# A change to a kernel

A Trainium2 kernel in raw Bass for eight cores. Each change is traced through the code before it is run; then its result is given, and at the end why.

## The inputs

From the reference program:

~~~python
kernel_name = 'mk_seq_postln_d1_jaxref_1024_3e93e3'
~~~

The reference program's inputs, by name, type and shape, before any split over the cores:

~~~text
L0_attn_x: float32 [8, 4096, 1024]
L0_attn_u: float32 [1024]
L0_attn_w: float32 [1024]
L0_attn_tmk: float32 [1024]
L0_attn_tmv: float32 [1024]
L0_attn_tmr: float32 [1024]
L0_attn_Wk: float32 [1024, 1024]
L0_attn_Wv: float32 [1024, 1024]
L0_attn_Wr: float32 [1024, 1024]
L0_attn_Wo: float32 [1024, 1024]
L0_attn_bo: float32 [1024]
L0_ffn_Wr: float32 [8, 1024]
L0_ffn_br: float32 [8]
L0_ffn_W1: float32 [8, 4096, 1024]
L0_ffn_b1: float32 [8, 4096]
L0_ffn_W2: float32 [8, 1024, 4096]
L0_ffn_b2: float32 [8, 1024]
L0_ffn_gamma: float32 [1024]
L0_ffn_beta: float32 [1024]
~~~

## The kernel

This version passes the check below. Parts that the changes do not touch are left out, as marked.

~~~python
import numpy as np
import concourse.bass as bass
import concourse.mybir as mybir
from concourse.bass_utils import run_bass_kernel_spmd
from contextlib import ExitStack
F32 = mybir.dt.float32
BF16 = mybir.dt.bfloat16
U32 = mybir.dt.uint32
AF = mybir.ActivationFunctionType
ALU = mybir.AluOpType
AX = mybir.AxisListType
T = 4096
D = 1024
JD = 8
E = 8
F = 4096
JF = 32
LN_EPS = 1e-5
TC = 512
NCH = T // TC
G8 = NCH * JD
B = 256
NB = (2 * T + E * (B - 1)) // B
REG = T
ID_ROWS = (REG * (E - 1) + (NB - E + 1) * B) // 2
NPAIR = JF // 2
SKIP = 1.0e6
WROWS = NPAIR * 128
NU = T // 256
IDW = 16
C_IO8, C_BASE, C_THR, C_IOB = 0, 8, 16, 32
C_OFFW = C_IOB + NB
C_TOK = C_OFFW + NPAIR
C_PID = C_TOK + T // 128
C_MSK = C_PID + 1
C_BR = C_MSK + 3
NCST = C_BR + E
def const_table():
    p = np.arange(128, dtype=np.float32)[:, None]
    one = np.ones((128, 1), np.float32)
    e = np.arange(E, dtype=np.float32)[None]
    thr = 256.0 * np.arange(16, dtype=np.float32)[None]
    thr[0, 0] = -1.0
    cols = [one * e, one * e * REG, one * thr, one * np.arange(NB, dtype=np.float32)[None],
            p + 128.0 * np.arange(NPAIR, dtype=np.float32)[None],
            p + 128.0 * np.arange(T // 128, dtype=np.float32)[None], p,
            (p == np.arange(3, dtype=np.float32)[None]).astype(np.float32)]
    return np.concatenate(cols, 1).astype(np.float32)
MIX_AT = (0, 2, 1, 2, 1, 2, 0, 0)
Z_AT = {2: 0, 4: 1, 6: 2}
def mix_units(j):
    lo = sum(MIX_AT[:j])
    return range(lo, lo + MIX_AT[j])
def dve_names():
    o = ["carry", "eps", "l32", "onesb", "onesf", "cum0", "x0", "idz", "umw", "n2w", "wmu", "wqbo",
         "bh", "bt", "bm", "bl", "bc1", "bc2", "bo3", "S", "rb"]
    def mix(n, j):
        return [f"xd{n}_{j}", f"mk{n}_{j}", f"mv{n}_{j}", f"mr{n}_{j}"]
    def z(n, tt):
        return [f"rt{n}_{tt}", f"z{n}_{tt}_0", f"z{n}_{tt}_1"]
    for j in range(JD):
        o += mix(0, j)
    o += ["xe0"]
    for s in range(NCH + 2):
        n, m = s - 1, s - 2
        for j in range(JD):
# ... lines 67 to 71 left out
            if j == 1:
                if s + 1 < NCH:
                    o += [f"xe{s + 1}"]
                if m >= 0:
                    o += [f"s4_{m}"]
# ... lines 77 to 115 left out
def act_names():
    o = ["sg0", "ra0", "rb0", "ea0", "eb0"]
    for s in range(NCH + 2):
        n, m = s - 1, s - 2
        for j in range(JD):
            g = s * JD + j
            if 1 <= g <= G8:
                o += [f"ln{g - 1}", f"rc{g - 1}"]
            if g + 1 < G8:
                o += [f"{k}{g + 1}" for k in ("ra", "rb", "ea", "eb")]
            if j == 0 and m >= 0:
                o += [f"sq{m}_3"]
            if j == 1 and m >= 0:
                o += [f"lv{m}", f"rs{m}"]
            if j == 4 and m >= 0:
                o += [f"ex{m}"]
            if 3 <= j <= 6 and m >= 0:
                o += [f"xb{m}_{j - 3}", f"x1_{m}_{j - 3}"]
            if j in (3, 5, 7) and 0 <= n < NCH:
                o += [f"sq{n}_{(j - 3) // 2}"]
            if j == 6 and s + 1 < NCH:
                o += [f"sg{s + 1}"]
    for b in range(NB):
        o += [f"h{b}_{jf}" for jf in range(JF)]
    for i in range(NU + 1):
        u, w = i, i - 1
        if u < NU:
            o += [f"A1_{u}_{k}" for k in range(2)]
        if w >= 0:
            o += [f"A4_{w}_{k}" for k in range(2)]
        if u < NU:
            o += [f"A2_{u}_{k}" for k in range(2)]
        if w >= 0:
            o += [f"A5_{w}_{k}" for k in range(2)]
        if u < NU:
            o += [f"A3_{u}_{k}" for k in range(2)]
        if w >= 0:
            o += [f"A6_{w}_{k}" for k in range(2)]
    return o
O_AFTER = {1: 0, 3: 1, 5: 2, 7: 3}
def pe_names():
    o = ["S", "boq", "xq0"]
    for s in range(NCH + 2):
        n, m = s - 1, s - 2
        for j in range(JD):
            g = s * JD + j
            if s < NCH:
                o += [f"k{g}", f"v{g}", f"r{g}"]
            if j == 0 and s + 1 < NCH:
                o += [f"xq{s + 1}"]
            if j == 5 and m >= 0:
                o += [f"rk{m}"]
            if j in O_AFTER and 0 <= n < NCH:
                o += [f"o{n}_{O_AFTER[j]}"]
        if s == 0:
            o += ["G"]
    o += ["tot", "tp0_0", "tp0_1"]
    for b in range(NB):
        o += [f"a{b}_{c}" for c in range(NPAIR)]
        if b + 1 < NB:
            o += [f"tp{b + 1}_0"]
        o += [f"d{b}_{c}" for c in range(NPAIR // 2)]
        if b + 1 < NB:
            o += [f"tp{b + 1}_1"]
        o += [f"d{b}_{c}" for c in range(NPAIR // 2, NPAIR)]
    return o
def values(order):
    t = {n: i + 1 for i, n in enumerate(order)}
    assert len(t) == len(order)
    return t
DVE = values(dve_names())
ACT = values(act_names())
PE = values(pe_names())
class Count:
    def __init__(self, table, sem):
        self.table, self.sem, self.n = table, sem, 0
    def __call__(self, ins, name):
        self.n += 1
        assert self.table[name] == self.n, (name, self.table[name], self.n)
        ins.then_inc(self.sem, 1)
def build():
    nc = bass.Bass("TRN2", target_bir_lowering=False)
    xH = nc.dram_tensor("xH", [128, JD, T], F32, kind="ExternalInput")
    xR = nc.dram_tensor("xR", [T, D], F32, kind="ExternalInput")
    wkH = nc.dram_tensor("wkH", [128, JD, D], F32, kind="ExternalInput")
    wvH = nc.dram_tensor("wvH", [128, JD, D], F32, kind="ExternalInput")
    wrH = nc.dram_tensor("wrH", [128, JD, D], F32, kind="ExternalInput")
    woH = nc.dram_tensor("woH", [128, JD, D], F32, kind="ExternalInput")
    wonH = nc.dram_tensor("wonH", [128, JD, D], F32, kind="ExternalInput")
    w1R = nc.dram_tensor("w1R", [E * WROWS, JD * 256], F32, kind="ExternalInput")
    w2R = nc.dram_tensor("w2R", [E * WROWS, 2 * D], F32, kind="ExternalInput")
    b1R = nc.dram_tensor("b1R", [E * 128, JF], F32, kind="ExternalInput")
    b2R = nc.dram_tensor("b2R", [E, D], F32, kind="ExternalInput")
    vecsH = nc.dram_tensor("vecsH", [128, 6, JD], F32, kind="ExternalInput")
    gbH = nc.dram_tensor("gbH", [128, 2, D], F32, kind="ExternalInput")
    boH = nc.dram_tensor("boH", [3, D], F32, kind="ExternalInput")
    wqH = nc.dram_tensor("wqH", [128, JD, E], F32, kind="ExternalInput")
    cstH = nc.dram_tensor("cstH", [128, NCST], F32, kind="ExternalInput")
    trH = nc.dram_tensor("trH", [128, 2, 128], F32, kind="ExternalInput")
    outH = nc.dram_tensor("outH", [T, D], F32, kind="ExternalOutput")
    idD = nc.dram_tensor("idD", [ID_ROWS, 2 * IDW], U32)
    x1bD = nc.dram_tensor("x1bD", [T, D], BF16)
    x1D = nc.dram_tensor("x1D", [T, D], F32)
    yD = nc.dram_tensor("yD", [NB * B, D], F32)
    with ExitStack() as stk:
        en = stk.enter_context
        regA = en(nc.sbuf_tensor("regA", [128, 16384], F32))
        regB = en(nc.sbuf_tensor("regB", [128, 18488], F32))
        regC = en(nc.sbuf_tensor("regC", [128, 14848], F32))
        cst = en(nc.sbuf_tensor("cst", [128, NCST], F32))
        vecs = en(nc.sbuf_tensor("vecs", [128, 6, JD], F32))
        dvec = en(nc.sbuf_tensor("dvec", [128, 3, JD], F32))
        wq = en(nc.sbuf_tensor("wq", [128, JD, E], F32))
        wqbo = en(nc.sbuf_tensor("wqbo", [128, JD, E], F32))
        gmat = en(nc.sbuf_tensor("gmat", [128, 2, JD, E], BF16))
        onesb = en(nc.sbuf_tensor("onesb", [128, 128], BF16))
        trid = en(nc.sbuf_tensor("trid", [128, 2, 128], BF16))
        bo3 = en(nc.sbuf_tensor("bo3", [3, D], BF16))
        carry = en(nc.sbuf_tensor("carry", [128, JD, 2], F32))
        epsc = en(nc.sbuf_tensor("epsc", [128, 1], F32))
        l32 = en(nc.sbuf_tensor("l32", [128, 1], F32))
        xqt = en(nc.sbuf_tensor("xqt", [128, 4, 4, E], F32))
        rts = en(nc.sbuf_tensor("rts", [128, 4, E], F32))
        srow = en(nc.sbuf_tensor("srow", [128, 2, E], F32))
        sums = en(nc.sbuf_tensor("sums", [128, 2, 4, 2], F32))
        sqs = en(nc.sbuf_tensor("sqs", [128, 2, 4], F32))
        st = en(nc.sbuf_tensor("st", [128, 6, 4], F32))
        lgt = en(nc.sbuf_tensor("lgt", [128, 4, 4, E], F32))
        mxv = en(nc.sbuf_tensor("mxv", [128, 4, 8], F32))
        mxi = en(nc.sbuf_tensor("mxi", [128, 4, 8], U32))
        ixf = en(nc.sbuf_tensor("ixf", [128, 4, 2], F32))
        ind = en(nc.sbuf_tensor("ind", [128, 2, 32, E], F32))
        indb = en(nc.sbuf_tensor("indb", [128, 4, E], BF16))
        cumb = en(nc.sbuf_tensor("cumb", [128, 5, E], BF16))
        wgt = en(nc.sbuf_tensor("wgt", [128, 2, 32], F32))
        rowf = en(nc.sbuf_tensor("rowf", [128, 2, 32], F32))
        rowu = en(nc.sbuf_tensor("rowu", [128, 2, 2, 4], U32))
        tab = en(nc.sbuf_tensor("tab", [128, 8, E], F32))
        idrow = en(nc.sbuf_tensor("idrow", [128, 2, 4, IDW], U32))
        idt = en(nc.sbuf_tensor("idt", [128, 3, 2 * IDW], U32))
        xidx = en(nc.sbuf_tensor("xidx", [128, NB], U32))
        widx = en(nc.sbuf_tensor("widx", [128, NB, NPAIR], U32))
        bidx = en(nc.sbuf_tensor("bidx", [128, 2, NB], U32))
        yidx = en(nc.sbuf_tensor("yidx", [128, 2, 32], U32))
        b1s = en(nc.sbuf_tensor("b1s", [128, JF], F32))
        cst2 = en(nc.sbuf_tensor("cst2", [128, 2, 2, 8], F32))
        psK = en(nc.psum_tensor("psK", [128, 512], F32))
        psV = [en(nc.psum_tensor(f"psV{i}", [128, 512], F32)) for i in range(2)]
        psR = [en(nc.psum_tensor(f"psR{i}", [128, 512], F32)) for i in range(2)]
        psO = [en(nc.psum_tensor(f"psO{i}", [128, 512], F32)) for i in range(2)]
        psM = en(nc.psum_tensor("psM", [128, 512], F32))
        sm_const = en(nc.semaphore("sm_const"))
        sm_w = [en(nc.semaphore(f"sm_proj{i}_loaded")) for i in range(4)]
        sm_wn = en(nc.semaphore("sm_won_loaded"))
        sm_tr = en(nc.semaphore("sm_trid_loaded"))
        sm_x = en(nc.semaphore("sm_x_loaded"))
        sm_xt = [en(nc.semaphore(f"sm_xtok_loaded{i}")) for i in range(2)]
        sm_x1 = en(nc.semaphore("sm_x1_stored"))
        sm_xb = en(nc.semaphore("sm_x1b_stored"))
        sm_idz = en(nc.semaphore("sm_ids_zeroed"))
        sm_id = [en(nc.semaphore(f"sm_ids_gathered{i}")) for i in range(3)]
        sm_sc = [en(nc.semaphore(f"sm_ids_scattered{i}")) for i in range(2)]
        sm_xg = [en(nc.semaphore(f"sm_rows_gathered{i}")) for i in range(2)]
        sm_b1 = en(nc.semaphore("sm_b1_loaded"))
        sm_b2 = en(nc.semaphore("sm_b2_loaded"))
        sm_w1 = [en(nc.semaphore(f"sm_w1_loaded{c}")) for c in range(NPAIR)]
        sm_w2 = [en(nc.semaphore(f"sm_w2_loaded{c}")) for c in range(NPAIR)]
        sm_y = [en(nc.semaphore(f"sm_y_stored{i}")) for i in range(2)]
        sm_gb = en(nc.semaphore("sm_gamma_loaded"))
        sm_cx = [en(nc.semaphore(f"sm_comb_x1_loaded{i}")) for i in range(3)]
        sm_cy = [en(nc.semaphore(f"sm_comb_y_gathered{i}")) for i in range(3)]
        sm_out = [en(nc.semaphore(f"sm_out_stored{i}")) for i in range(3)]
        sm_dve = en(nc.semaphore("sm_dve_step"))
        sm_act = en(nc.semaphore("sm_act_step"))
        sm_pe = en(nc.semaphore("sm_pe_step"))
        sm_pool = en(nc.semaphore("sm_pool_step"))
        blk = en(nc.Block())
        def carve(reg, off, *shape, dt=F32):
            n = int(np.prod(shape))
            if dt == BF16:
                ap = reg.ap()[:, off:off + n // 2].bitcast(BF16)
            else:
                ap = reg.ap()[:, off:off + n]
            if len(shape) > 1:
                dims = " ".join(f"d{i}" for i in range(len(shape)))
                ap = ap.rearrange(f"p ({dims}) -> p {dims}", **{f"d{i}": k for i, k in enumerate(shape)})
            return ap
        wproj = [carve(regA, 4096 * i, JD, D, dt=BF16) for i in range(4)]
        xch = carve(regB, 0, JD, TC + 1)
        oM = JD * (TC + 1)
        kmix = [carve(regB, oM + 2048 * i, JD, TC, dt=BF16) for i in range(2)]
        vmix = [carve(regB, oM + 4096 + 2048 * i, JD, TC, dt=BF16) for i in range(2)]
        rsig = carve(regB, oM + 8192, JD, TC, dt=BF16)
# ... lines 309 to 313 left out
        xtok = [carve(regC, 4096 + 4096 * i, 4, D) for i in range(2)]
        x1bf = carve(regC, 12288, 4, D, dt=BF16)
# ... lines 316 to 345 left out
        V_U, V_W, V_TMK, V_TMV, V_TMR, V_BO = range(6)
        D_UMW, D_N2W, D_WMU = range(3)
        def vcol(i, j):
            return vecs[:, i, j:j + 1]
        def dcol(i, j):
            return dvec[:, i, j:j + 1]
        psMb = psM.ap().bitcast(BF16).rearrange("p (j c) -> p j c", j=JD)
        def rep(ap, *shape):
            return ap.broadcast_to(list(shape))
        def cc_(lo, n):
            return cst[:, lo:lo + n]
        FB1 = [psK, psV[0], psV[1]]
        FB2 = [psR[0], psR[1], psO[0], psO[1]]
        ALL_CONST = 16 * 4
        @blk.sync
        def _(sp):
            sp.dma_start(xch[:, :, 1:TC + 1], xH.ap()[:, :, 0:TC]).then_inc(sm_x, 16)
            sp.dma_start(vecs[:], vecsH.ap()).then_inc(sm_const, 16)
            sp.dma_start(wq[:], wqH.ap()).then_inc(sm_const, 16)
            sp.dma_start(cst[:], cstH.ap()).then_inc(sm_const, 16)
            sp.dma_start(bof[0:3, :], boH.ap()).then_inc(sm_const, 16)
            for s in range(NCH + 2):
                m = s - 2
                if s + 1 < NCH:
                    sp.wait_ge(sm_act, ACT[f"sg{s}"])
                    t0 = (s + 1) * TC
                    sp.dma_start(xch, xH.ap()[:, :, t0 - 1:t0 + TC]).then_inc(sm_x, 16)
                if s == 0:
                    sp.dma_start(won, wonH.ap()).then_inc(sm_wn, 16)
                    sp.wait_ge(sm_dve, DVE["idz"])
                    idflat = idD.ap().rearrange("(p r) k -> p (r k)", p=128)
                    per = 2 * IDW * ID_ROWS // 128
                    for i, lo in enumerate(range(0, per, 2048)):
                        hi = min(per, lo + 2048)
                        sp.dma_start(idflat[:, lo:hi], idz[:, 0:hi - lo].bitcast(U32)).then_inc(sm_idz, 16)
                if m >= 0:
                    for tt in range(4):
                        sp.wait_ge(sm_act, ACT[f"x1_{m}_{tt}"])
                        r0 = m * TC + tt * 128
                        sp.dma_start(x1bD.ap()[r0:r0 + 128, :], x1bf[:, tt, :]).then_inc(sm_xb, 16)
                        sp.dma_start(x1D.ap()[r0:r0 + 128, :], xtok[m % 2][:, tt, :]).then_inc(sm_x1, 16)
                    sp.wait_ge(sm_x1, 64 * (m + 1))
                if s < NCH:
                    if s < 2:
                        sp.wait_ge(sm_pe, PE["G"])
                    sp.dma_start(xtok[s % 2], xR.ap()[s * TC:(s + 1) * TC, :].rearrange("(t p) d -> p t d", p=128)
                                 ).then_inc(sm_xt[s % 2], 16)
            for b in range(NB):
                for h in range(2):
                    sp.wait_ge(sm_dve, DVE[f"yo{b}_{2 * h + 1}"])
                    sp.dma_start(yD.ap()[b * B + h:(b + 1) * B:2, :], ys[b % 2][h]).then_inc(sm_y[b % 2], 16)
            sp.wait_ge(sm_pe, PE[f"d{NB - 1}_{NPAIR - 1}"])
            sp.dma_start(gambet, gbH.ap()).then_inc(sm_gb, 16)
            def load_x1(u):
                sp.dma_start(cbx[u % 3][:, :, 0, :],
                             x1D.ap()[u * 256:(u + 1) * 256, :].rearrange("(h p) d -> p h d", p=128)
                             ).then_inc(sm_cx[u % 3], 16)
# ... lines 403 to 414 left out
        def _(pool):
            pool.wait_ge(sm_x, 16)
            for i, src in enumerate((wkH, wvH, wrH, woH)):
                pool.dma_start(wproj[i], src.ap()).then_inc(sm_w[i], 16)
                if i == 0:
                    pool.dma_start(trid[:], trH.ap()).then_inc(sm_tr, 16)
# ... lines 421 to 423 left out
            def scatter(n):
                pool.wait_ge(sm_dve, DVE[f"td_{n}"])
                for tt in range(4):
                    for k in range(2):
                        pool.indirect_dma_start(
                            ids, bass.IndirectOffsetOnAxis(rowu[:, n % 2, k, tt:tt + 1], 0),
                            idrow[:, n % 2, tt, :], None).then_inc(sm_sc[n % 2], 16)
            def gather_ids(b):
                if b >= 3:
                    pool.wait_ge(sm_xg[(b - 3) % 2], 32 * ((b - 3) // 2 + 1))
                pool.indirect_dma_start(idt[:, b % 3, :], None, idD.ap(),
                                        bass.IndirectOffsetOnAxis(xidx[:, b:b + 1], 0)).then_inc(sm_id[b % 3], 16)
            def gather_x(b):
                pool.wait_ge(sm_id[b % 3], 16 * (b // 3 + 1))
                if b >= 2:
                    pool.wait_ge(sm_pe, PE[f"tp{b - 2}_1"])
                for h in range(2):
                    pool.indirect_dma_start(
                        xg[b % 2][h], None, x1bD.ap(), bass.IndirectOffsetOnAxis(idt[:, b % 3, IDW * h:IDW * h + 1], 0)
                        ).then_inc(sm_xg[b % 2], 16)
            def gather_b1(b):
                if b:
                    pool.wait_ge(sm_act, ACT[f"h{b - 1}_{JF - 1}"])
                pool.indirect_dma_start(
                    b1s[:], None, b1R.ap(), bass.IndirectOffsetOnAxis(bidx[:, 0, b:b + 1], 0),
                    bounds_check=lim_b1, oob_is_err=False).then_inc(sm_b1, 16)
            def gather_b2(b):
                if b:
                    pool.wait_ge(sm_dve, DVE[f"yo{b - 1}_3"])
                pool.indirect_dma_start(
                    b2t, None, b2R.ap(), bass.IndirectOffsetOnAxis(bidx[:, 1, b:b + 1], 0),
                    bounds_check=lim_b2, oob_is_err=False).then_inc(sm_b2, 16)
            def gather_w1(b, c):
                pool.wait_ge(sm_pe, PE[f"a{b - 1}_{c}"])
                pool.indirect_dma_start(
                    w1f[c], None, w1R.ap(),
                    bass.IndirectOffsetOnAxis(widx[:, b, c:c + 1], 0),
                    bounds_check=lim_w, oob_is_err=False).then_inc(sm_w1[c], 16)
            def gather_w2(b, c):
                pool.wait_ge(sm_pe, PE[f"d{b - 1}_{c}"])
                pool.indirect_dma_start(
                    w2f[c], None, w2R.ap(),
                    bass.IndirectOffsetOnAxis(widx[:, b, c:c + 1], 0),
                    bounds_check=lim_w, oob_is_err=False).then_inc(sm_w2[c], 16)
            pool.wait_ge(sm_idz, 48)
            for n in range(NCH - 1):
                scatter(n)
            pool.wait_ge(sm_dve, DVE[f"w{G8 - 1}"])
# ... lines 472 to 474 left out
            scatter(NCH - 1)
            for i in range(2):
# ... lines 477 to 480 left out
            pool.wait_ge(sm_xb, 64 * NCH)
# ... lines 482 to 500 left out
            def gather_y(u):
                for h in range(2):
                    for k in range(2):
                        pool.indirect_dma_start(
                            cb[u % 3][h][1 + k], None, yD.ap(),
                            bass.IndirectOffsetOnAxis(yidx[:, k, 2 * u + h:2 * u + h + 1], 0)
                            ).then_inc(sm_cy[u % 3], 16)
# ... lines 508 to 521 left out
        def _(v):
            done = Count(DVE, sm_dve)
            def own(name):
                v.wait_ge(sm_dve, DVE[name])
# ... lines 526 to 551 left out
            done(v.scalar_tensor_tensor(bo3[:], bog[0:3], cst[0:3, C_MSK + 2:C_MSK + 3], bof[0:3],
                                        ALU.mult, ALU.add), "bo3")
            v.wait_ge(sm_pe, PE["boq"])
            done(v.tensor_copy(srow[:, 0], psM[:, 0:E]), "S")
            done(v.tensor_add(srow[:, 1], psM[:, E:2 * E], cc_(C_BR, E)), "rb")
            def x_logits(n):
                v.wait_ge(sm_pe, PE[f"xq{n}"])
                done(v.tensor_copy(xqt[:, n % 4], psM[:, 0:4 * E].rearrange("p (t e) -> p t e", t=4)), f"xe{n}")
            def mix(n, j):
                if j == 0:
                    v.wait_ge(sm_x, 16 * (n + 1))
                    if n >= 2:
                        v.wait_ge(sm_pe, PE[f"v{8 * (n - 2) + 7}"])
                d = xdb[j % 2]
                xsh = xch[:, j, 0:TC]
                done(v.tensor_sub(d, xch[:, j, 1:TC + 1], xsh), f"xd{n}_{j}")
                own(f"xd{n}_{j}")
                done(v.scalar_tensor_tensor(kmix[n % 2][:, j, :], d, vcol(V_TMK, j), xsh, ALU.mult, ALU.add),
                     f"mk{n}_{j}")
                done(v.scalar_tensor_tensor(vmix[n % 2][:, j, :], d, vcol(V_TMV, j), xsh, ALU.mult, ALU.add),
                     f"mv{n}_{j}")
                if j == 0:
                    v.wait_ge(sm_pe, PE[f"xq{n}"])
                done(v.scalar_tensor_tensor(xsh, d, vcol(V_TMR, j), xsh, ALU.mult, ALU.add), f"mr{n}_{j}")
            def z_tile(n, tt):
                if tt == 0:
                    v.wait_ge(sm_xt[n % 2], 16 * (n // 2 + 1))
                v.wait_ge(sm_pe, PE[f"o{n}_{tt}"])
                done(v.tensor_copy(rts[:, tt], psM[:, 64 + E * tt:64 + E * (tt + 1)]), f"rt{n}_{tt}")
                for h in range(2):
                    xt = xtok[n % 2][:, tt, h * 512:(h + 1) * 512]
                    done(v.scalar_tensor_tensor(xt, psO[h][:], 1.0, xt, ALU.mult, ALU.add,
                                                accum_out=sums[:, n % 2, tt, h:h + 1]), f"z{n}_{tt}_{h}")
            def lohi(ap, lo):
                return ap[:, lo:lo + 1]
            for j in range(JD):
                mix(0, j)
            x_logits(0)
            for s in range(NCH + 2):
                n, m = s - 1, s - 2
                for j in range(JD):
                    g = s * JD + j
                    if j == 0 and s == 1:
                        v.wait_ge(sm_pe, PE["G"])
                        gps = psM[:, 0:64].rearrange("p (j e) -> p j e", j=JD)
                        done(v.tensor_copy(gmat[:, 0], gps), "gh")
# ... lines 598 to 607 left out
                    if j == 1:
                        if s + 1 < NCH:
                            x_logits(s + 1)
                        if m >= 0:
                            v.wait_ge(sm_act, ACT[f"sq{m}_3"])
                            own(f"s3_{m}")
                            done(v.scalar_tensor_tensor(st[:, 3], sqs[:, m % 2], 1.0 / D, st[:, 2],
                                                        ALU.mult, ALU.subtract), f"s4_{m}")
# ... lines 616 to 618 left out
                    if j == 2 and m >= 0:
                        v.wait_ge(sm_act, ACT[f"rs{m}"])
                        rstd = st[:, 4]
                        done(v.scalar_tensor_tensor(st[:, 5], st[:, 1], -1.0, rstd, ALU.mult, ALU.mult), f"s5_{m}")
                        done(v.tensor_add(lgt[:, 0], rts[:], xqt[:, m % 4]), f"l0_{m}")
# ... lines 624 to 711 left out
            def t1(i):
                return tab[:, i, :]
            def row(ap):
                return ap.rearrange("p (b o) -> p b o", o=1)
# ... lines 716 to 767 left out
            def evict_xt(b, i):
                v.wait_ge(sm_pe, PE[f"tp{b}_{i}"])
                done(v.tensor_copy(xT[b % 2][:, :, i * 128:(i + 1) * 128], psMb), f"xt{b}_{i}")
# ... lines 771 to 798 left out
            def cs_(u, k):
                return cst2[:, u % 2, :, k]
            def stats(u, name, a0, a1):
                done(v.tensor_scalar_mul(cs_(u, 2), cs_(u, a0), 1.0 / D), f"{name}_{u}_0")
                own(f"{name}_{u}_0")
                done(v.tensor_mul(cs_(u, 3), cs_(u, 2), cs_(u, 2)), f"{name}_{u}_1")
                own(f"{name}_{u}_1")
                done(v.scalar_tensor_tensor(cs_(u, 3), cs_(u, a1), 1.0 / D, cs_(u, 3), ALU.mult, ALU.subtract),
                     f"{name}_{u}_2")
            for i in range(NU + 1):
# ... lines 809 to 839 left out
                if u < NU:
                    v.wait_ge(sm_act, ACT[f"A2_{u}_1"])
                    done(v.scalar_tensor_tensor(cs_(u, 7), cs_(u, 2), -1.0, cs_(u, 6), ALU.mult, ALU.mult), f"c3_{u}")
                if w >= 0:
                    v.wait_ge(sm_act, ACT[f"A5_{w}_1"])
                    done(v.scalar_tensor_tensor(cs_(w, 7), cs_(w, 2), -1.0, cs_(w, 6), ALU.mult, ALU.mult), f"c6_{w}")
        @blk.scalar
        def _(a):
            done = Count(ACT, sm_act)
            def own(name):
                a.wait_ge(sm_act, ACT[name])
            def sigmoid(n):
                a.wait_ge(sm_dve, DVE[f"mr{n}_7"])
                if n:
                    a.wait_ge(sm_pe, PE[f"r{8 * n - 1}"])
                done(a.activation(rsig, xch[:, :, 0:TC], AF.Sigmoid), f"sg{n}")
            def evict_k(g):
                a.wait_ge(sm_pe, PE[f"k{g}"])
                if g >= 2:
                    a.wait_ge(sm_dve, DVE[f"w{g - 2}"])
                t, j = jt[g % 2], g % 8
                done(a.activation(t[:, 0], psK[:], AF.Relu, bias=dcol(D_WMU, j), scale=-1.0), f"ra{g}")
                done(a.activation(t[:, 1], psK[:], AF.Relu, bias=dcol(D_UMW, j)), f"rb{g}")
                own(f"ra{g}")
                done(a.activation(t[:, 0], t[:, 0], AF.Exp, scale=-1.0), f"ea{g}")
                own(f"rb{g}")
                done(a.activation(t[:, 1], t[:, 1], AF.Exp, bias=dcol(D_N2W, j), scale=-1.0), f"eb{g}")
            def square(n, tt):
                a.wait_ge(sm_dve, DVE[f"z{n}_{tt}_1"])
                if n or tt:
                    own(f"sq{n - (tt == 0)}_{(tt - 1) % 4}")
                done(a.activation(junk, xtok[n % 2][:, tt, :], AF.Square, accum_out=sqs[:, n % 2, tt:tt + 1]),
                     f"sq{n}_{tt}")
            sigmoid(0)
            a.wait_ge(sm_dve, DVE["bo3"])
            evict_k(0)
            for s in range(NCH + 2):
                n, m = s - 1, s - 2
                for j in range(JD):
# ... lines 879 to 885 left out
                    if g + 1 < G8:
                        evict_k(g + 1)
                    if j == 0 and m >= 0:
                        square(m, 3)
                    if j == 1 and m >= 0:
                        a.wait_ge(sm_dve, DVE[f"s4_{m}"])
                        done(a.activation(st[:, 4], st[:, 3], AF.Ln, bias=epsc[:, 0:1]), f"lv{m}")
                        own(f"lv{m}")
# ... lines 894 to 897 left out
                    if 3 <= j <= 6 and m >= 0:
                        tt = j - 3
                        if tt == 0:
                            a.wait_ge(sm_dve, DVE[f"s5_{m}"])
                            if m:
                                a.wait_ge(sm_xb, 64 * m)
                            else:
                                a.wait_ge(sm_idz, 48)
                        z = xtok[m % 2][:, tt, :]
                        done(a.activation(x1bf[:, tt, :], z, AF.Identity, bias=st[:, 5, tt:tt + 1],
                                          scale=st[:, 4, tt:tt + 1]), f"xb{m}_{tt}")
# ... lines 909 to 914 left out
            for b in range(NB):
                a.wait_ge(sm_b1, 16 * (b + 1))
                for jf in range(JF):
                    c, half = jf // 2, jf % 2
                    a.wait_ge(sm_pe, PE[f"a{b}_{c}"])
                    if b == 0 and jf == 0:
                        a.wait_ge(sm_x1, 64 * NCH)
                    done(a.activation(hT[:, jf, :], FB1[c % 3][:, half * B:(half + 1) * B], AF.Relu,
                                      bias=b1s[:, jf:jf + 1]), f"h{b}_{jf}")
            def square2(u, h, col):
                done(a.activation(cb[u % 3][h][1], cb[u % 3][h][2], AF.Square,
                                  accum_out=cst2[:, u % 2, h, col:col + 1]), f"A{1 if col == 1 else 4}_{u}_{h}")
            def rstd(u, name):
                done(a.activation(cst2[:, u % 2, :, 6], cst2[:, u % 2, :, 3], AF.Ln, bias=epsc[:, 0:1]),
                     f"{name}_{u}_0")
                own(f"{name}_{u}_0")
                done(a.activation(cst2[:, u % 2, :, 6], cst2[:, u % 2, :, 6], AF.Exp, scale=-0.5), f"{name}_{u}_1")
            def norm(u, h, name):
                done(a.activation(cb[u % 3][h][1], cb[u % 3][h][2], AF.Identity,
                                  bias=cst2[:, u % 2, h, 7:8], scale=cst2[:, u % 2, h, 6:7]), f"{name}_{u}_{h}")
# ... lines 935 to 959 left out
        def _(t):
# ... lines 961 to 967 left out
            def x_logits(n):
                t.wait_ge(sm_x, 16 * (n + 1))
                for tt in range(4):
                    for j in range(JD):
                        mm = t.matmul(psM[:, E * tt:E * (tt + 1)], xch[:, j, 1 + tt * 128:1 + (tt + 1) * 128],
                                      wq[:, j, :], start=(j == 0), stop=(j == JD - 1))
                done(mm, f"xq{n}")
            def project(out, w, jE, src):
                for i in range(JD):
                    mm = t.matmul(out, w[:, i, jE * 128:(jE + 1) * 128], src[:, i, :], start=(i == 0),
                                  stop=(i == JD - 1))
                return mm
            def o_tile(n, tt):
                ts = slice(tt * 128, (tt + 1) * 128)
                rt = psM[:, 64 + E * tt:64 + E * (tt + 1)]
                for je in range(JD):
                    lhs = wkvr[n % 2][:, je, ts]
                    for h in range(2):
                        t.matmul(psO[h][:], lhs, wproj[3][:, je, h * 512:(h + 1) * 512], start=(je == 0), stop=False)
                    for k in range(2):
                        last = je == JD - 1 and k == 1
                        t.matmul(rt, lhs, gmat[:, k, je, :], start=(je == 0 and k == 0), stop=last)
                for h in range(2):
                    mm = t.matmul(psO[h][:], onesb[0:3, :], bo3[:, h * 512:(h + 1) * 512], start=False, stop=True)
                done(mm, f"o{n}_{tt}")
            t.wait_ge(sm_dve, DVE["rb"])
            x_logits(0)
            for s in range(NCH + 2):
                n, m = s - 1, s - 2
                for j in range(JD):
                    g = s * JD + j
                    if s < NCH:
# ... lines 1000 to 1003 left out
                        if g:
                            t.wait_ge(sm_act, ACT[f"rb{g - 1}"])
                        done(project(psK[:], wproj[0], j, kmix[s % 2]), f"k{g}")
                        if s == 0 and j == 0:
# ... lines 1008 to 1013 left out
                        if j == 0:
                            t.wait_ge(sm_act, ACT[f"sg{s}"])
                        if g >= 2:
                            t.wait_ge(sm_dve, DVE[f"q{g - 2}"])
                        done(project(psR[g % 2][:], wproj[2], j, rsig), f"r{g}")
                    if j == 0 and s + 1 < NCH:
                        if s == 0:
                            t.wait_ge(sm_dve, DVE["xe0"])
                        elif s == 1:
                            t.wait_ge(sm_dve, DVE["gl"])
                        else:
                            t.wait_ge(sm_dve, DVE[f"rt{m}_3"])
                        x_logits(s + 1)
                    if j == 5 and m >= 0:
                        if m == 0:
                            t.wait_ge(sm_tr, 16)
                        t.wait_ge(sm_dve, DVE[f"cu4_{m}"])
                        t.wait_ge(sm_dve, DVE[f"rt{n}_1" if n < NCH else f"rt{m}_3"])
                        rk = psM[:, 128:160]
                        t.matmul(rk, trid[:, 0, :], indb[:].rearrange("p t e -> p (t e)"), start=True, stop=False)
                        done(t.matmul(rk, onesb[:], cumb[:, 0:4].rearrange("p t e -> p (t e)"), start=False, stop=True),
                             f"rk{m}")
                    if j in O_AFTER and 0 <= n < NCH:
                        tt = O_AFTER[j]
                        if tt == 0:
# ... lines 1039 to 1042 left out
                            if s + 1 < NCH:
                                t.wait_ge(sm_dve, DVE[f"xe{s + 1}"])
                            if n:
                                t.wait_ge(sm_dve, DVE[f"z{n - 1}_3_1"])
                        else:
                            t.wait_ge(sm_dve, DVE[f"z{n}_{tt - 1}_1"])
# ... lines 1049 to 1051 left out
                if s == 0:
                    t.wait_ge(sm_wn, 16)
                    t.wait_ge(sm_dve, DVE["xe1"])
# ... lines 1055 to 1061 left out
            def transposes(b, i):
                if i == 0:
                    t.wait_ge(sm_xg[b % 2], 32 * (b // 2 + 1))
                for j in range(JD):
                    mm = t.transpose(psMb[:, j, :], xg[b % 2][i][:, j * 128:(j + 1) * 128], trid[:, 1, :])
                done(mm, f"tp{b}_{i}")
            def down(b, c):
                t.wait_ge(sm_w2[c], 16 * (b + 1))
                t.wait_ge(sm_act, ACT[f"h{b}_{2 * c + 1}"])
                for jf in (2 * c, 2 * c + 1):
                    for h in range(2):
                        for dh in range(2):
                            mm = t.matmul(FB2[2 * h + dh][:], hT[:, jf, h * 128:(h + 1) * 128],
                                          w2s[c][:, jf % 2, dh * 512:(dh + 1) * 512],
                                          start=(jf == 0), stop=(jf == JF - 1))
                done(mm, f"d{b}_{c}")
# ... lines 1078 to 1107 left out
def _prep_shared(inp):
    f32 = np.float32
    def A(k):
        return np.asarray(inp[k], f32)
    def projH(Wm):
        return np.ascontiguousarray(Wm.T.reshape(JD, 128, D).transpose(1, 0, 2))
# ... lines 1114 to 1132 left out
    d["cstH"] = np.ascontiguousarray(
        np.concatenate([const_table(), np.broadcast_to(A("L0_ffn_br")[None], (128, E))], 1))
# ... lines 1135 to 1152 left out
~~~

## The check

Each version is built for the chip and then run in the instruction-level simulator with its race detector on. The run must end, and the outputs must be finite and agree with the reference within bounds. A version can fail by a data race, a semaphore race, a deadlock, NaN or inf, wrong values, a read of memory that it has not written, or a refusal by the build. The simulator fills memory that was never written with NaN and refuses most reads of bytes that still belong to an earlier tile.

## Change 1, to the kernel above

~~~diff
--- before.py
+++ after.py
@@ -34,7 +34,8 @@
 C_PID = C_TOK + T // 128
 C_MSK = C_PID + 1
 C_BR = C_MSK + 3
-NCST = C_BR + E
+C_EYE = C_BR + E
+NCST = C_EYE + E
 def const_table():
     p = np.arange(128, dtype=np.float32)[:, None]
     one = np.ones((128, 1), np.float32)
@@ -60,7 +61,6 @@
         return [f"rt{n}_{tt}", f"z{n}_{tt}_0", f"z{n}_{tt}_1"]
     for j in range(JD):
         o += mix(0, j)
-    o += ["xe0"]
     for s in range(NCH + 2):
         n, m = s - 1, s - 2
         for j in range(JD):
@@ -69,11 +69,8 @@
                 o += ["gh", "gl"]
             if j == 0 and m >= 0:
                 o += z(m, 3) + [f"s1_{m}", f"s2_{m}", f"s3_{m}"]
-            if j == 1:
-                if s + 1 < NCH:
-                    o += [f"xe{s + 1}"]
-                if m >= 0:
-                    o += [f"s4_{m}"]
+            if j == 1 and m >= 0:
+                o += [f"s4_{m}"]
             if s + 1 < NCH:
                 for u in mix_units(j):
                     o += mix(s + 1, u)
@@ -114,15 +111,19 @@
             o += [f"c6_{w}"]
     return o
 def act_names():
-    o = ["sg0", "ra0", "rb0", "ea0", "eb0"]
+    o = ["xv0", "xe0", "sg0", "ra0", "rb0", "ea0", "eb0"]
     for s in range(NCH + 2):
         n, m = s - 1, s - 2
         for j in range(JD):
             g = s * JD + j
             if 1 <= g <= G8:
                 o += [f"ln{g - 1}", f"rc{g - 1}"]
+            if j == 0 and s + 1 < NCH:
+                o += [f"xv{s + 1}"]
             if g + 1 < G8:
                 o += [f"{k}{g + 1}" for k in ("ra", "rb", "ea", "eb")]
+            if j == 0 and s + 1 < NCH:
+                o += [f"xe{s + 1}"]
             if j == 0 and m >= 0:
                 o += [f"sq{m}_3"]
             if j == 1 and m >= 0:
@@ -130,7 +131,7 @@
             if j == 4 and m >= 0:
                 o += [f"ex{m}"]
             if 3 <= j <= 6 and m >= 0:
-                o += [f"xb{m}_{j - 3}", f"x1_{m}_{j - 3}"]
+                o += [f"x1_{m}_{j - 3}"]
             if j in (3, 5, 7) and 0 <= n < NCH:
                 o += [f"sq{n}_{(j - 3) // 2}"]
             if j == 6 and s + 1 < NCH:
@@ -154,7 +155,7 @@
     return o
 O_AFTER = {1: 0, 3: 1, 5: 2, 7: 3}
 def pe_names():
-    o = ["S", "boq", "xq0"]
+    o = ["S", "boq", "xl0", "xq0"]
     for s in range(NCH + 2):
         n, m = s - 1, s - 2
         for j in range(JD):
@@ -162,6 +163,8 @@
             if s < NCH:
                 o += [f"k{g}", f"v{g}", f"r{g}"]
             if j == 0 and s + 1 < NCH:
+                o += [f"xl{s + 1}"]
+            if j == 1 and s + 1 < NCH:
                 o += [f"xq{s + 1}"]
             if j == 5 and m >= 0:
                 o += [f"rk{m}"]
@@ -305,14 +308,13 @@
         oM = JD * (TC + 1)
         kmix = [carve(regB, oM + 2048 * i, JD, TC, dt=BF16) for i in range(2)]
         vmix = [carve(regB, oM + 4096 + 2048 * i, JD, TC, dt=BF16) for i in range(2)]
-        rsig = carve(regB, oM + 8192, JD, TC, dt=BF16)
+        rsig = [carve(regB, oM + 8192, JD, TC, dt=BF16), carve(regC, 12288, JD, TC, dt=BF16)]
         oJ = oM + 8192 + 2048
         jt = [carve(regB, oJ + 3 * TC * i, 3, TC) for i in range(2)]
         oX = oJ + 6 * TC
         xdb = [carve(regB, oX + TC * i, TC) for i in range(2)]
         wkvr = [carve(regC, 2048 * i, JD, TC, dt=BF16) for i in range(2)]
         xtok = [carve(regC, 4096 + 4096 * i, 4, D) for i in range(2)]
-        x1bf = carve(regC, 12288, 4, D, dt=BF16)
         junk = carve(regC, 14336, D, dt=BF16)
         idz = carve(regC, 12288, 2048)
         onesf = carve(regC, 14336, 128)
@@ -345,6 +347,8 @@
         gambet = carve(regB, 12288, 2, D)
         V_U, V_W, V_TMK, V_TMV, V_TMR, V_BO = range(6)
         D_UMW, D_N2W, D_WMU = range(3)
+        xls = widx[:].rearrange("p b c -> p (b c)")[0:E, 0:TC].bitcast(F32)
+        eye = cst[0:E, C_EYE:C_EYE + E]
         def vcol(i, j):
             return vecs[:, i, j:j + 1]
         def dcol(i, j):
@@ -366,11 +370,8 @@
             sp.dma_start(bof[0:3, :], boH.ap()).then_inc(sm_const, 16)
             for s in range(NCH + 2):
                 m = s - 2
-                if s + 1 < NCH:
-                    sp.wait_ge(sm_act, ACT[f"sg{s}"])
-                    t0 = (s + 1) * TC
-                    sp.dma_start(xch, xH.ap()[:, :, t0 - 1:t0 + TC]).then_inc(sm_x, 16)
                 if s == 0:
+                    sp.wait_ge(sm_act, ACT["sg0"])
                     sp.dma_start(won, wonH.ap()).then_inc(sm_wn, 16)
                     sp.wait_ge(sm_dve, DVE["idz"])
                     idflat = idD.ap().rearrange("(p r) k -> p (r k)", p=128)
@@ -382,9 +383,9 @@
                     for tt in range(4):
                         sp.wait_ge(sm_act, ACT[f"x1_{m}_{tt}"])
                         r0 = m * TC + tt * 128
-                        sp.dma_start(x1bD.ap()[r0:r0 + 128, :], x1bf[:, tt, :]).then_inc(sm_xb, 16)
                         sp.dma_start(x1D.ap()[r0:r0 + 128, :], xtok[m % 2][:, tt, :]).then_inc(sm_x1, 16)
                     sp.wait_ge(sm_x1, 64 * (m + 1))
+                    sp.wait_ge(sm_xb, 64 * (m + 1))
                 if s < NCH:
                     if s < 2:
                         sp.wait_ge(sm_pe, PE["G"])
@@ -428,6 +429,11 @@
                         pool.indirect_dma_start(
                             ids, bass.IndirectOffsetOnAxis(rowu[:, n % 2, k, tt:tt + 1], 0),
                             idrow[:, n % 2, tt, :], None).then_inc(sm_sc[n % 2], 16)
+            def store_x1b(n, lo, hi):
+                for tt in range(lo, hi):
+                    pool.wait_ge(sm_act, ACT[f"x1_{n}_{tt}"])
+                    r0 = n * TC + tt * 128
+                    pool.dma_start(x1bD.ap()[r0:r0 + 128, :], xtok[n % 2][:, tt, :]).then_inc(sm_xb, 16)
             def gather_ids(b):
                 if b >= 3:
                     pool.wait_ge(sm_xg[(b - 3) % 2], 32 * ((b - 3) // 2 + 1))
@@ -467,12 +473,16 @@
                     bounds_check=lim_w, oob_is_err=False).then_inc(sm_w2[c], 16)
             pool.wait_ge(sm_idz, 48)
             for n in range(NCH - 1):
+                store_x1b(n, 0, 2)
                 scatter(n)
+                store_x1b(n, 2, 4)
             pool.wait_ge(sm_dve, DVE[f"w{G8 - 1}"])
             for c in range(NPAIR):
                 pool.dma_start(w1f[c], w1R.ap()[c * 128:(c + 1) * 128, :]
                                ).then_inc(sm_w1[c], 16)
+            store_x1b(NCH - 1, 0, 2)
             scatter(NCH - 1)
+            store_x1b(NCH - 1, 2, 4)
             for i in range(2):
                 pool.wait_ge(sm_sc[i], 64 * NCH)
             pool.wait_ge(sm_dve, DVE["tb2u"])
@@ -554,9 +564,6 @@
             v.wait_ge(sm_pe, PE["boq"])
             done(v.tensor_copy(srow[:, 0], psM[:, 0:E]), "S")
             done(v.tensor_add(srow[:, 1], psM[:, E:2 * E], cc_(C_BR, E)), "rb")
-            def x_logits(n):
-                v.wait_ge(sm_pe, PE[f"xq{n}"])
-                done(v.tensor_copy(xqt[:, n % 4], psM[:, 0:4 * E].rearrange("p (t e) -> p t e", t=4)), f"xe{n}")
             def mix(n, j):
                 if j == 0:
                     v.wait_ge(sm_x, 16 * (n + 1))
@@ -571,7 +578,7 @@
                 done(v.scalar_tensor_tensor(vmix[n % 2][:, j, :], d, vcol(V_TMV, j), xsh, ALU.mult, ALU.add),
                      f"mv{n}_{j}")
                 if j == 0:
-                    v.wait_ge(sm_pe, PE[f"xq{n}"])
+                    v.wait_ge(sm_pe, PE[f"xl{n}"])
                 done(v.scalar_tensor_tensor(xsh, d, vcol(V_TMR, j), xsh, ALU.mult, ALU.add), f"mr{n}_{j}")
             def z_tile(n, tt):
                 if tt == 0:
@@ -586,7 +593,6 @@
                 return ap[:, lo:lo + 1]
             for j in range(JD):
                 mix(0, j)
-            x_logits(0)
             for s in range(NCH + 2):
                 n, m = s - 1, s - 2
                 for j in range(JD):
@@ -605,14 +611,11 @@
                         done(v.tensor_scalar_mul(st[:, 1], st[:, 0], 1.0 / D), f"s2_{m}")
                         own(f"s2_{m}")
                         done(v.tensor_mul(st[:, 2], st[:, 1], st[:, 1]), f"s3_{m}")
-                    if j == 1:
-                        if s + 1 < NCH:
-                            x_logits(s + 1)
-                        if m >= 0:
-                            v.wait_ge(sm_act, ACT[f"sq{m}_3"])
-                            own(f"s3_{m}")
-                            done(v.scalar_tensor_tensor(st[:, 3], sqs[:, m % 2], 1.0 / D, st[:, 2],
-                                                        ALU.mult, ALU.subtract), f"s4_{m}")
+                    if j == 1 and m >= 0:
+                        v.wait_ge(sm_act, ACT[f"sq{m}_3"])
+                        own(f"s3_{m}")
+                        done(v.scalar_tensor_tensor(st[:, 3], sqs[:, m % 2], 1.0 / D, st[:, 2],
+                                                    ALU.mult, ALU.subtract), f"s4_{m}")
                     if s + 1 < NCH:
                         for u in mix_units(j):
                             mix(s + 1, u)
@@ -620,6 +623,7 @@
                         v.wait_ge(sm_act, ACT[f"rs{m}"])
                         rstd = st[:, 4]
                         done(v.scalar_tensor_tensor(st[:, 5], st[:, 1], -1.0, rstd, ALU.mult, ALU.mult), f"s5_{m}")
+                        v.wait_ge(sm_act, ACT[f"xe{m}"])
                         done(v.tensor_add(lgt[:, 0], rts[:], xqt[:, m % 4]), f"l0_{m}")
                         own(f"l0_{m}")
                         done(v.tensor_tensor(lgt[:, 0], lgt[:, 0],
@@ -850,9 +854,22 @@
                 a.wait_ge(sm_act, ACT[name])
             def sigmoid(n):
                 a.wait_ge(sm_dve, DVE[f"mr{n}_7"])
-                if n:
-                    a.wait_ge(sm_pe, PE[f"r{8 * n - 1}"])
-                done(a.activation(rsig, xch[:, :, 0:TC], AF.Sigmoid), f"sg{n}")
+                if n == 1:
+                    a.wait_ge(sm_idz, 48)
+                if n >= 2:
+                    a.wait_ge(sm_pe, PE[f"r{8 * (n - 1) - 1}"])
+                done(a.activation(rsig[n % 2], xch[:, :, 0:TC], AF.Sigmoid), f"sg{n}")
+                if n + 1 < NCH:
+                    own(f"sg{n}")
+                    t0 = (n + 1) * TC
+                    a.dma_start(xch, xH.ap()[:, :, t0 - 1:t0 + TC]).then_inc(sm_x, 16)
+            def x_logits_rows(n):
+                a.wait_ge(sm_pe, PE[f"xl{n}"])
+                done(a.activation(xls, psO[1][0:E, :], AF.Identity), f"xv{n}")
+            def x_logits_tokens(n):
+                a.wait_ge(sm_pe, PE[f"xq{n}"])
+                done(a.activation(xqt[:, n % 4], psM[:, 0:4 * E].rearrange("p (t e) -> p t e", t=4), AF.Identity),
+                     f"xe{n}")
             def evict_k(g):
                 a.wait_ge(sm_pe, PE[f"k{g}"])
                 if g >= 2:
@@ -870,6 +887,8 @@
                     own(f"sq{n - (tt == 0)}_{(tt - 1) % 4}")
                 done(a.activation(junk, xtok[n % 2][:, tt, :], AF.Square, accum_out=sqs[:, n % 2, tt:tt + 1]),
                      f"sq{n}_{tt}")
+            x_logits_rows(0)
+            x_logits_tokens(0)
             sigmoid(0)
             a.wait_ge(sm_dve, DVE["bo3"])
             evict_k(0)
@@ -883,8 +902,12 @@
                         done(a.activation(t[:, 1], t[:, 0], AF.Ln, scale=float(2.0 ** 32)), f"ln{g - 1}")
                         own(f"ln{g - 1}")
                         done(a.activation(t[:, 1], t[:, 1], AF.Exp, bias=l32[:, 0:1], scale=-1.0), f"rc{g - 1}")
+                    if j == 0 and s + 1 < NCH:
+                        x_logits_rows(s + 1)
                     if g + 1 < G8:
                         evict_k(g + 1)
+                    if j == 0 and s + 1 < NCH:
+                        x_logits_tokens(s + 1)
                     if j == 0 and m >= 0:
                         square(m, 3)
                     if j == 1 and m >= 0:
@@ -899,13 +922,7 @@
                         tt = j - 3
                         if tt == 0:
                             a.wait_ge(sm_dve, DVE[f"s5_{m}"])
-                            if m:
-                                a.wait_ge(sm_xb, 64 * m)
-                            else:
-                                a.wait_ge(sm_idz, 48)
                         z = xtok[m % 2][:, tt, :]
-                        done(a.activation(x1bf[:, tt, :], z, AF.Identity, bias=st[:, 5, tt:tt + 1],
-                                          scale=st[:, 4, tt:tt + 1]), f"xb{m}_{tt}")
                         done(a.activation(z, z, AF.Identity, bias=st[:, 5, tt:tt + 1],
                                           scale=st[:, 4, tt:tt + 1]), f"x1_{m}_{tt}")
                     if j in (3, 5, 7) and 0 <= n < NCH:
@@ -967,10 +984,13 @@
                 done(mm, name)
             def x_logits(n):
                 t.wait_ge(sm_x, 16 * (n + 1))
+                for j in range(JD):
+                    mm = t.matmul(psO[1][0:E, :], wq[:, j, :], xch[:, j, 1:TC + 1], start=(j == 0), stop=(j == JD - 1))
+                done(mm, f"xl{n}")
+            def x_logits_tokens(n):
+                t.wait_ge(sm_act, ACT[f"xv{n}"])
                 for tt in range(4):
-                    for j in range(JD):
-                        mm = t.matmul(psM[:, E * tt:E * (tt + 1)], xch[:, j, 1 + tt * 128:1 + (tt + 1) * 128],
-                                      wq[:, j, :], start=(j == 0), stop=(j == JD - 1))
+                    mm = t.matmul(psM[:, E * tt:E * (tt + 1)], xls[:, tt * 128:(tt + 1) * 128], eye, start=True, stop=True)
                 done(mm, f"xq{n}")
             def project(out, w, jE, src):
                 for i in range(JD):
@@ -992,6 +1012,7 @@
                 done(mm, f"o{n}_{tt}")
             t.wait_ge(sm_dve, DVE["rb"])
             x_logits(0)
+            x_logits_tokens(0)
             for s in range(NCH + 2):
                 n, m = s - 1, s - 2
                 for j in range(JD):
@@ -1015,15 +1036,19 @@
                             t.wait_ge(sm_act, ACT[f"sg{s}"])
                         if g >= 2:
                             t.wait_ge(sm_dve, DVE[f"q{g - 2}"])
-                        done(project(psR[g % 2][:], wproj[2], j, rsig), f"r{g}")
+                        done(project(psR[g % 2][:], wproj[2], j, rsig[s % 2]), f"r{g}")
                     if j == 0 and s + 1 < NCH:
+                        if m >= 0:
+                            t.wait_ge(sm_dve, DVE[f"z{m}_3_1"])
+                        x_logits(s + 1)
+                    if j == 1 and s + 1 < NCH:
                         if s == 0:
-                            t.wait_ge(sm_dve, DVE["xe0"])
+                            t.wait_ge(sm_act, ACT["xe0"])
                         elif s == 1:
                             t.wait_ge(sm_dve, DVE["gl"])
                         else:
                             t.wait_ge(sm_dve, DVE[f"rt{m}_3"])
-                        x_logits(s + 1)
+                        x_logits_tokens(s + 1)
                     if j == 5 and m >= 0:
                         if m == 0:
                             t.wait_ge(sm_tr, 16)
@@ -1041,7 +1066,7 @@
                                 t.wait_ge(sm_dve, DVE["gl"])
                             t.wait_ge(sm_dve, DVE[f"w{8 * n + 7}"])
                             if s + 1 < NCH:
-                                t.wait_ge(sm_dve, DVE[f"xe{s + 1}"])
+                                t.wait_ge(sm_act, ACT[f"xe{s + 1}"])
                             if n:
                                 t.wait_ge(sm_dve, DVE[f"z{n - 1}_3_1"])
                         else:
@@ -1051,7 +1076,7 @@
                         o_tile(n, tt)
                 if s == 0:
                     t.wait_ge(sm_wn, 16)
-                    t.wait_ge(sm_dve, DVE["xe1"])
+                    t.wait_ge(sm_act, ACT["xe1"])
                     for je in range(JD):
                         for i in range(JD):
                             mm = t.matmul(psM[:, E * je:E * (je + 1)], won[:, i, je * 128:(je + 1) * 128], wq[:, i, :],
@@ -1131,7 +1156,7 @@
     d["boH"] = np.ascontiguousarray(np.broadcast_to(A("L0_attn_bo")[None], (3, D)))
     d["wqH"] = np.ascontiguousarray(A("L0_ffn_Wr").T.reshape(JD, 128, E).transpose(1, 0, 2))
     d["cstH"] = np.ascontiguousarray(
-        np.concatenate([const_table(), np.broadcast_to(A("L0_ffn_br")[None], (128, E))], 1))
+        np.concatenate([const_table(), np.broadcast_to(A("L0_ffn_br")[None], (128, E)), np.eye(128, E, dtype=f32)], 1))
     k = np.arange(128)
     d["trH"] = np.ascontiguousarray(
         np.stack([(k[:, None] < k[None]).astype(f32), np.eye(128, dtype=f32)], 1))
~~~

### Trace

1. The hunks, in order.
   - NCST gains eight columns (C_EYE).
   - `dve_names` loses `xe*`. `act_names` gains `xv*` and `xe*` and loses `xb*`. `pe_names` gains `xl*` and moves `xq{s+1}` to j=1.
   - `rsig` becomes two buffers, the second at regC 12288. `x1bf` goes. `xls` aliases `widx`, and `eye` is in `cst`.
   - SP loses the `xch` reloads and the `x1bD` stores, and gains a wait on `sm_xb`.
   - Pool gains `store_x1b`.
   - DVE loses `x_logits`, `mr` waits on `xl`, and `l0` waits on `xe`.
   - ACT issues the `xch` reload, evicts `xv` and `xe`, and loses the waits before `xb`.
   - PE forms logits as [8, 512] in psO[1], then turns them through `eye` into psM.
   - `cstH` gains `np.eye(128, E)`.

2. Constants and operands. The table, the E bias columns and the E eye columns add up to NCST, so `cst[0:8, C_EYE:C_EYE+8]` is the 8x8 identity. `widx` has NB=39 times 16 = 624 words per partition, and `xls` takes 512. The first matmul has K=128, M=8, N=512 fp32, which is one bank. The second has K=8, M=128, N=8. Both operands start at partition 0, so both are legal.

3. Can `xls` be overwritten early? `xv{n}` follows `xe{n-1}` on ACT, and `xe{n-1}` waited on `xq{n-1}`, the last reader. PE reads after `t.wait_ge(sm_act, ACT[f"xv{n}"])`. The table stage that needs `widx` comes after the routing of all chunks, which passed `v.wait_ge(sm_act, ACT[f"xe{m}"])`. The exact `widx` write is left out.

4. psO[1]. At s>=2 PE waits on `z{m}_3_1`, the last read of that bank. At s=1 the earlier content was `xl1`, read by `xv1`, which PE awaited before `xq1`. `o{n}_0` at j=1 follows `xq{s+1}` and so `xv{s+1}`. The bank is never shared by two engines at once.

5. psM. `xq1` waits on `xe0`; G waits on `xe1`; `xq2` waits on `gl`; later ones wait on `rt{m}_3`. `o{n}_0` waits on `xe{s+1}`. Each `start=True` clears bits only between finished groups, since PE runs matmuls in order. This closes.

6. `xch` reload from ACT. `sg{n}` waits on `mr{n}_7`, and `mr{n}_0` waits on `xl{n}`, so PE and DVE are through; `own(f"sg{n}")` covers ACT's read. Loads run for n=0..6, each after the preceding value of `sm_x` was consumed, so 16*(n+1) is exact.

7. `rsig[1]` at words 12288 to 14336 overlaps `idz`. ID_ROWS = 18432, so `per` = 4608 and three DMAs give 48; `sg1` waits on 48. For n=2, `r7` is the last reader of `rsig[0]`; for n=7, `r47` is chunk 5's last. The other carves in lines 316 to 345 are left out.

8. `xqt` slot n%4: `xe{n}` comes after `xq{n}`, which for n>=3 waited on `rt{n-3}_3`, after `l0_{n-4}` on DVE. This closes.

9. Is there a cycle at j=0 and j=1? ACT runs `rc{8s-1}`, `xv`, `evict_k(8s+1)`, `xe`, `sq{m}_3`. `xe` needs PE's `r{8s+1}`, which needs `q{8s-1}`. `evict_k` already needed `w{8s-1}` before `sq{m}_3`, and DVE's `s4` awaits that `sq`. The place of `q` is left out; nothing printed makes a cycle.

10. `store_x1b` casts F32 to BF16. The Trainium skill's DMA page reserves a casting DMA for GpSimd, and Pool issues it. Reuse of `xtok` for chunk m+2 waits on `sm_x1` and `sm_xb`, both 64*(m+1). `hT` comes after the gathers, which come after `sm_xb` 64*NCH.

11. Do four stores of chunk m alone meet `sp.wait_ge(sm_xb, 64 * (m + 1))`? Pool does not wait on `sm_xb` between chunks. Formerly ACT's `a.wait_ge(sm_xb, 64 * m)` stood before `x1_{m}_0`, so stores of one chunk started after the previous total; that wait is deleted. The skill's DMA page says completion is not FIFO on an issuing queue, and that two DMAs in flight on one semaphore can fill each other's count.

12. Middle trip, m=2. SP's wait for 192 precedes the load of chunk 4, then `z4_0`, then `o4_1` on PE (s=5, j=3), then `k44`. ACT at j=3 runs `evict_k(44)` before `x1_3_0`. So chunk 3's first store follows the wait, and this trip is ordered indirectly.

13. m=5. The wait is 384, before the load of chunk 7. `x1_6_0` is at s=8, j=3, where g=67, so `if g + 1 < G8` skips `evict_k` and the chain is gone. `x1_6_0` needs `s5_6`. On DVE at j=2 only the mixes stand before `s5`, and `z7_0`, at j=2 by `Z_AT`, can only come in the later lines. No printed wait puts Pool's store of (6,0) after chunk 5's stores.

14. m=6, last such trip. SP waits for 448 at s=8 and loads nothing afterwards. Pool issues chunk 6's stores, waits on `w63`, issues the `w1f` loads, then stores chunk 7 after `x1_7_0`. Nothing in `x1_7_0`'s ancestry (`s5_7`, `z7_3`) includes chunk 6's store completion or SP's wait. Sixteen increments of (7,0) can therefore stand in for unfinished ones of (6,3). Could Pool's queue order them? The skill denies that for write completion.

15. The trip at m=5 would also let the `xtok[1]` load start over bytes still being read, but it is the same semaphore ambiguity. The rest closes. The strongest finding is the `sm_xb` wait at 384 and 448, met by increments of two chunks with no order between them. The forecast is a semaphore race; the doubt is whether the long time between chunks hides it from the detector.

Verdict before the run: it fails with a semaphore race (chance of passing: 36 in 100).

### Result

The version failed with a semaphore race.

~~~text
SemaphoreRace: Pool (I-554) increments semaphore 111:sm_x1b_stored from 384 to 400 and is not ordered after SP (I-125)'s wait for it >= 384, which can be met by Pool (I-529) (incremented it to 336), Pool (I-531) (incremented it to 352), Pool (I-550) (incremented it to 368), Pool (I-552) (incremented it to 384) and also by Pool (I-531) (incremented it to 352), Pool (I-550) (incremented it to 368), Pool (I-552) (incremented it to 384) and this update: on hardware the wait may pass after either.
~~~

## Trying a fix

Step 13 found this: SP (I-125) waits for `sm_xb` >= 384, Pool (I-529) to (I-552) are chunk 5's stores, and Pool (I-554) is chunk 6's first. Step 14 names the twin at 448. `store_x1b` must hold each next chunk until the preceding total has landed.

~~~diff
--- before.py
+++ after.py
@@ -431,4 +431,6 @@
                             idrow[:, n % 2, tt, :], None).then_inc(sm_sc[n % 2], 16)
             def store_x1b(n, lo, hi):
+                if n and lo == 0:
+                    pool.wait_ge(sm_xb, 64 * n)
                 for tt in range(lo, hi):
                     pool.wait_ge(sm_act, ACT[f"x1_{n}_{tt}"])
~~~

Every store of chunk n now follows all 64 * n increments of the earlier chunks, so an uncounted increment is ordered after the counted ones at 384 and 448 alike. Those stores are already issued and need nothing later from Pool, so no cycle arises. The totals stay 64 per chunk. The remaining risk is a fault after chunk 6 that this stop hid, likely in reuse of regC or psM by left-out lines. Chance of passing: 77 in 100.

The patched version passed the check.

The run confirms that ordering chunk n's stores after the earlier ones clears the fault, at 384 and with SP's wait for 448 in the same program; it was not on a chip. The patch cures the fault and keeps the casting stores. It gives up overlap between chunk 6's stores and chunk 5's, and between 7's and 6's. "must hold" is too strong: a store ordered after SP's wait is safe too.

## Why change 1 failed

The deciding rule is the detector's: for a wait for at least a count, an increment that it did not count is safe when ordered after the wait or after the increments that it counted. The Trainium skill's DMA page agrees that two DMAs in flight on one semaphore can fill each other's count. In the passing kernel SP had no such wait, and ACT's `a.wait_ge(sm_xb, 64 * m)` kept each chunk's stores behind the completion of the chunk before. A chip could otherwise load chunk 7 over `xtok[1]` while it is still being stored (not run).

The trace in hindsight. The forecast was right. Step 13 decided it: "No printed wait puts Pool's store of (6,0) after chunk 5's stores". Step 12 explains why lower values are not reported first, and step 11 names the deleted wait. The result settles the closing doubt whether time between chunks hides the race: the detector judges order. Step 14's second ambiguity was not reported by itself; the wait in the patched version covers it too. Step 14's "loads nothing afterwards" is true only of `xtok`: SP later issues other loads, `gambet` among them. Steps 3, 7 and 9 lean on lines marked as left out, and step 10's remark on `hT` is unsupported by a printed carve.

To carry over. When a change moves DMA stores to another queue and deletes a wait on their running count, check for each wait value, the last trips included, that the next increment of that semaphore is ordered after the wait or after the increments that the wait counted.
